# A change to a kernel

A Trainium2 kernel in raw Bass. Each change is traced through the code before it is run; then its result is given, and at the end why.

## The inputs

From the reference program:

~~~python
kernel_name = 'mk_dlrm_tower_d1_rec_r8_466c62'
~~~

The reference program's inputs, by name, type and shape:

~~~text
dense_ctx: float32 [512, 16]
ids: int32 [512, 32]
tbl_0: float32 [125000, 64]
tbl_1: float32 [125000, 64]
tbl_2: float32 [125000, 64]
tbl_3: float32 [1000, 64]
tbl_4: float32 [12500, 64]
tbl_5: float32 [12500, 64]
tbl_6: float32 [1250, 64]
tbl_7: float32 [12500, 64]
tbl_8: float32 [1250, 64]
tbl_9: float32 [1000, 64]
tbl_10: float32 [1000, 64]
tbl_11: float32 [1000, 64]
tbl_12: float32 [12500, 64]
tbl_13: float32 [1250, 64]
tbl_14: float32 [1250, 64]
tbl_15: float32 [1250, 64]
tbl_16: float32 [1000, 64]
tbl_17: float32 [12500, 64]
tbl_18: float32 [12500, 64]
tbl_19: float32 [12500, 64]
tbl_20: float32 [1250, 64]
tbl_21: float32 [1250, 64]
tbl_22: float32 [1250, 64]
tbl_23: float32 [1250, 64]
tbl_24: float32 [1000, 64]
tbl_25: float32 [1250, 64]
tbl_26: float32 [1250, 64]
tbl_27: float32 [1000, 64]
tbl_28: float32 [1000, 64]
tbl_29: float32 [1250, 64]
tbl_30: float32 [1250, 64]
tbl_31: float32 [1250, 64]
W_top1: float32 [208, 512]
b_top1: float32 [512]
W_top2: float32 [512, 256]
b_top2: float32 [256]
W_top3: float32 [256, 1]
L0_rec_w0: float32 [128, 1024]
L0_rec_b0: float32 [128]
L0_rec_w1: float32 [128, 2048]
L0_rec_b1: float32 [128]
~~~

## The kernel

This version passes the check below.

~~~python
from contextlib import ExitStack
import concourse.bass as bass
from concourse import mybir
import numpy as np
F32 = mybir.dt.float32
F32R = mybir.dt.float32r
I32 = mybir.dt.int32
ALU = mybir.AluOpType
ACT = mybir.ActivationFunctionType
AX_X = mybir.AxisListType.X
P = 128
B, F, D = 512, 32, 64
H = 64
NC = B // P
NS = 8
N = NS * D
G = B // NS
GC = P // NS
T = 4
LAST = G - 1
REPEATS = 5
LAYER_2 = "ACBD"
HALF = dict(A=0, C=0, B=1, D=1)
SWAP = dict(A=0, C=1, B=0, D=1)
ZF, ZS = 5, 3
def mode(unit):
    name, g = unit
    if name in "PD":
        return "F"
    if g == LAST and name != "A":
        return "F" if name == "B" else "V"
    if name == "A" and g < 11 and g % 2:
        return "F"
    if name == "C" and g < 11:
        return "P" if g % 2 else "V"
    if name == "C" and g < 43:
        return "V" if g % 3 == 0 else "P"
    return "P"
FIRST_BATCHES = [(0, 0, 12), (0, 12, 12), (0, 24, 6), (0, 30, 2)]
PER_PERIOD = [[3] * 10 + [2], [2] * 16, [2] * 16]
LATER_BATCHES = [(c, sum(PER_PERIOD[c - 1][:i]), n) for c in range(1, NC) for i, n in enumerate(PER_PERIOD[c - 1])]
BATCHES = FIRST_BATCHES + LATER_BATCHES
BATCH_SEMS = 4
STORES = [sum(min(m, REPEATS) for b, _, m in BATCHES if b == c) for c in range(NC)]
def gathered_count(n):
    return 16 * sum(BATCHES[i][2] for i in range(n % BATCH_SEMS, n + 1, BATCH_SEMS))
def batch_of(g):
    return len(FIRST_BATCHES) + g if g < len(LATER_BATCHES) else None
def period(g):
    if g < 0:
        return [("P", 0)]
    return [u for u in [("A", g), ("P", g + 1), ("C", g), ("B", g), ("D", g)] if u[1] < G]
UNITS = [u for g in range(-1, G) for u in period(g)]
WHOLE = [u for u in UNITS if mode(u) == "F"]
SPLIT = [u for u in UNITS if mode(u) != "F"]
LOW = {m: [u for u in SPLIT if mode(u) == m] for m in "PV"}
NTH = {u: i + 1 for i, u in enumerate(UNITS)}
NTH_WHOLE = {u: i + 1 for i, u in enumerate(WHOLE)}
NTH_SPLIT = {u: i + 1 for i, u in enumerate(SPLIT)}
NTH_LOW = {u: i + 1 for m in "PV" for i, u in enumerate(LOW[m])}
WHOLE_NAMES = "PABD"
SPLIT_NAMES = "ACB"
def slot(u):
    return (NTH[u] - 1) % ZF
def split_slot(u):
    return (NTH_SPLIT[u] - 1) % ZS
def closing(g):
    if mode(("B", g)) != "F":
        return ("B", g)
    return ("C", g) if mode(("C", g)) != "F" else ("D", g)
def view(t, offset, dims):
    whole = t[:]
    return bass.AP(tensor=whole.tensor, offset=offset, ap=[list(whole.ap[0])] + [list(d) for d in dims])
def dlrm_tower(nc, dense_ctx, ids, tables, W_top1, b_top1, W_top2, b_top2, W_top3, w0, b0, w1, b1,
               eye, out):
    with ExitStack() as ctx:
        def sb(name, shape, dt=F32):
            return ctx.enter_context(nc.sbuf_tensor(name, shape, dt))
        def ps(name, shape):
            return ctx.enter_context(nc.psum_tensor(name, shape, F32))
        def sem(name):
            return ctx.enter_context(nc.semaphore(name))
        emb = sb("emb", [P, 2, F, D])
        idx = sb("idx", [P, NC, F], I32)
        wh = sb("wh", [P, len(SPLIT_NAMES), T, P], F32R)
        wl = sb("wl", [P, len(SPLIT_NAMES), T, P], F32R)
        wf = sb("wf", [P, len(WHOLE_NAMES), T, P])
        wSf = sb("wSf", [P, P])
        wS = sb("wS", [P, P], F32R)
        ident = sb("ident", [P, P])
        bias0 = sb("bias0", [P, 1])
        bias1 = sb("bias1", [P, 1])
        xs = sb("xs", [P, 3 * T + 2, N])
        zf = sb("zf", [P, ZF, T, N])
        zh = sb("zh", [P, ZS, T, N], F32R)
        zl = sb("zl", [P, ZS, T, N], F32R)
        zS = sb("zS", [P, N], F32R)
        zd = sb("zd", [P, B])
        zsum2 = sb("zsum2", [P, B])
        wt1a = sb("wt1a", [P, B])
        wt1b = sb("wt1b", [P, B])
        wt2 = sb("wt2", [P, 4, 256])
        wt3 = sb("wt3", [P, 2])
        bt1 = sb("bt1", [P, 4])
        bt2 = sb("bt2", [P, 2])
        dense = sb("dense", [P, NC, 16])
        xd = [xs[:, 0:T], xs[:, T:2 * T]]
        xe = xs[:, 2 * T:3 * T]
        x0 = xs[:, 3 * T]
        xt = xs[:, 3 * T + 1]
        xs_flat = xs[:].rearrange("p t n -> p (t n)")
        w0_twice = xs_flat[:, 0:2048]
        w0_ext = xs_flat[:, 2048:4096]
        w1_nat = xs_flat[:, 4096:6144]
        zf_flat = zf[:].rearrange("p a t n -> p (a t n)")
        w1_ext = zf_flat[:, 0:4096]
        sym = zf_flat[:, 4096:4096 + 512]
        sym16 = zf_flat[:, 4608:4608 + 128]
        w1_rot = zf_flat[:, 5120:5120 + 2048]
        emb_flat = emb[:].rearrange("p c f d -> p (c f d)")
        act1 = emb_flat[:, 0:2048].rearrange("p (m n) -> p m n", m=4)
        act2 = emb_flat[:, 2048:3072].rearrange("p (m n) -> p m n", m=2)
        yrow = emb_flat[0:1, 3072:3584]
        py1 = ps("py1", [P, 2, N])
        py2 = ps("py2", [P, 2, N])
        hid = ps("hid", [P, 2, N])
        px0 = ps("px0", [P, N])
        pzS = ps("pzS", [P, N])
        banks = [py1[:, 0], py2[:, 0], py2[:, 1], hid[:, 0], hid[:, 1]]
        top1 = [hid[:, 0], hid[:, 1], px0[:], py1[:, 0]]
        top2 = [pzS[:], py1[:, 1]]
        x_dram = nc.dram_tensor("x_dram", [NC, REPEATS * F, P * D], F32, kind="Internal")
        ids_in, consts_in, cin_in, top_in = sem("ids_in"), sem("consts_in"), sem("cin_in"), sem("top_in")
        gathered = [sem("gathered%d" % i) for i in range(BATCH_SEMS)]
        x_stored = [sem("x_stored%d" % c) for c in range(NC)]
        cleared, w_doubled, w_turned = sem("cleared"), sem("w_doubled"), sem("w_turned")
        w_high, w_low, s_low, dense_turned = sem("w_high"), sem("w_low"), sem("s_low"), sem("dense_turned")
        x0_in, xt_in, xe_in = sem("x0_in"), sem("xt_in"), sem("xe_in")
        xd_in = [sem("xd_in0"), sem("xd_in1")]
        x0_ready = sem("x0_ready")
        mult, hi, used_whole, used_split = sem("mult"), sem("hi"), sem("used_whole"), sem("used_split")
        lo = dict(V=sem("lo_v"), P=sem("lo_p"))
        s_mult, s_hi, s_lo = sem("s_mult"), sem("s_hi"), sem("s_lo")
        y1_ready, straight, swapped = sem("y1_ready"), sem("straight"), sem("swapped")
        dir1_ready, dir2_ready = sem("dir1_ready"), sem("dir2_ready")
        sum1_done, sum2_done = sem("sum1_done"), sem("sum2_done")
        top_mm, top_act = sem("top_mm"), sem("top_act")
        y_ready, y_out = sem("y_ready"), sem("y_out")
        def need_low(eng, u):
            eng.wait_ge(lo[mode(u)], NTH_LOW[u])
        def need_used(eng, u):
            if mode(u) == "F":
                eng.wait_ge(used_whole, NTH_WHOLE[u])
            else:
                eng.wait_ge(used_split, NTH_SPLIT[u])
        block = ctx.enter_context(nc.Block())
        @block.sync
        def _(sp):
            sp.dma_start(idx[:], ids.rearrange("(c p) f -> p c f", p=P)).then_inc(ids_in, 16)
            sp.dma_start(ident[:], eye).then_inc(consts_in, 16)
            sp.dma_start(w0_twice[:, 0:1024], w0).then_inc(cin_in, 16)
            sp.dma_start(w0_twice[:, 1024:2048], w0).then_inc(cin_in, 16)
            sp.dma_start(w1_nat, w1).then_inc(cin_in, 16)
            sp.dma_start(bias0[:], b0.rearrange("(p a) -> p a", a=1)).then_inc(consts_in, 16)
            sp.dma_start(bias1[:], b1.rearrange("(p a) -> p a", a=1)).then_inc(consts_in, 16)
            sp.dma_start(wt1a[H:P, :], W_top1[0:H, :]).then_inc(top_in, 16)
            sp.dma_start(wt1b[:], W_top1[H:H + P, :]).then_inc(top_in, 16)
            sp.dma_start(wt2[:], W_top2.rearrange("(k p) n -> p k n", p=P)).then_inc(top_in, 16)
            sp.dma_start(wt3[:], W_top3.rearrange("(k p) n -> p (k n)", p=P), allow_slow_non_contiguous=True).then_inc(top_in, 16)
            sp.dma_start(bt1[:], b_top1.rearrange("(k p) -> p k", p=P), allow_slow_non_contiguous=True).then_inc(top_in, 16)
            sp.dma_start(bt2[:], b_top2.rearrange("(k p) -> p k", p=P), allow_slow_non_contiguous=True).then_inc(top_in, 16)
            sp.dma_start(dense[:], dense_ctx.rearrange("(c p) n -> p c n", p=P)).then_inc(top_in, 16)
            sp.wait_ge(cleared, 2)
            sp.dma_start(wt1a[0:16, :], W_top1[H + P:H + P + 16, :]).then_inc(top_in, 16)
            def store_batch(n):
                c, f, m = BATCHES[n]
                sp.wait_ge(gathered[n % BATCH_SEMS], gathered_count(n))
                if m < REPEATS:
                    for i in range(m):
                        dst = x_dram[c, f + i:f + i + 1, :]
                        sp.dma_start(bass.AP(tensor=dst.tensor, offset=dst.offset, ap=[[D, P], [F * P * D, REPEATS], [1, D]]),
                                     view(emb, (c % 2 * F + f + i) * D, [[0, REPEATS], [1, D]])).then_inc(x_stored[c], 16)
                else:
                    for i in range(REPEATS):
                        dst = x_dram[c, i * F + f:i * F + f + 1, :]
                        sp.dma_start(bass.AP(tensor=dst.tensor, offset=dst.offset, ap=[[D, P], [P * D, m], [1, D]]),
                                     emb[:, c % 2, f:f + m, :]).then_inc(x_stored[c], 16)
            def rows(k, r):
                return x_dram[k // GC, r:r + 1, N * (k % GC):N * (k % GC) + N]
            def run_of_rows(k, r):
                src = rows(k, r)
                return bass.AP(tensor=src.tensor, offset=src.offset, ap=[[P * D, P], [1, N]])
            def block_rows(k, j, t):
                src = rows(k, 4 * t + j)
                return bass.AP(tensor=src.tensor, offset=src.offset, ap=[[P * D, F], [4 * P * D, T], [1, N]])
            def load_x0(k):
                if k % GC == 0:
                    sp.wait_ge(x_stored[k // GC], 16 * STORES[k // GC])
                if k >= 1:
                    sp.wait_ge(x0_ready, k)
                sp.dma_start(x0, run_of_rows(k, 0)).then_inc(x0_in, 16)
            def load_xt(k):
                if k >= 1:
                    sp.wait_ge(s_mult, k)
                sp.dma_start(xt, run_of_rows(k, 16)).then_inc(xt_in, 16)
            def load_xd(k):
                if k >= 2:
                    sp.wait_ge(mult, NTH["C", k - 2])
                for j in (0, 2, 1, 3):
                    sp.dma_start(xd[k % 2][F * j:F * j + F], block_rows(k, j, 0)).then_inc(xd_in[k % 2], 16)
            def load_xe(k):
                if k >= 1:
                    sp.wait_ge(mult, NTH["D", k - 1])
                for j in (0, 2, 1, 3):
                    sp.dma_start(xe[F * j:F * j + F], block_rows(k, j, T)).then_inc(xe_in, 16)
            for n in range(len(FIRST_BATCHES)):
                store_batch(n)
            sp.wait_ge(w_turned, 6)
            load_x0(0)
            load_xd(0)
            load_xt(0)
            load_xd(1)
            load_x0(1)
            load_xt(1)
            load_xe(0)
            for g in range(G):
                if g + 2 < G:
                    load_x0(g + 2)
                    load_xt(g + 2)
                    load_xd(g + 2)
                if g >= 1 and batch_of(g - 1) is not None:
                    store_batch(batch_of(g - 1))
                if g + 1 < G:
                    load_xe(g + 1)
            sp.wait_ge(y_ready, 1)
            sp.dma_start(out.rearrange("b a -> a b"), yrow).then_inc(y_out, 16)
            sp.wait_ge(y_out, 16)
        @block.gpsimd
        def _(pool):
            pool.wait_ge(ids_in, 16)
            def gather(n, i):
                c, first, m = BATCHES[n]
                if i >= m:
                    return
                f = first + i
                if i == 0 and c >= 2:
                    pool.wait_ge(x_stored[c - 2], 16 * STORES[c - 2])
                if i == 0 and n >= BATCH_SEMS:
                    pool.wait_ge(gathered[n % BATCH_SEMS], gathered_count(n - BATCH_SEMS))
                pool.indirect_dma_start(
                    out=emb[:, c % 2, f, :], out_offset=None, in_=tables[f],
                    in_offset=bass.IndirectOffsetOnAxis(ap=idx[:, c, f:f + 1], axis=0),
                ).then_inc(gathered[n % BATCH_SEMS], 16)
            def low(u):
                if mode(u) != "P":
                    return
                s, q = slot(u), split_slot(u)
                pool.wait_ge(hi, NTH_SPLIT[u])
                pool.tensor_tensor(zl[:, q], zf[:, s], zh[:, q].bitcast(F32), ALU.subtract).then_inc(lo["P"], 1)
            for n, (_, _, m) in enumerate(FIRST_BATCHES):
                for i in range(m):
                    gather(n, i)
            for g in range(G):
                n = batch_of(g)
                low(("A", g))
                if n is not None:
                    gather(n, 0)
                low(("C", g))
                if n is not None:
                    gather(n, 1)
                low(("B", g))
                if n is not None:
                    gather(n, 2)
        @block.scalar
        def _(act):
            for b, name in enumerate("PACBD"):
                act.wait_ge(w_turned, b + 1)
                if name in WHOLE_NAMES:
                    act.activation(wf[:, WHOLE_NAMES.index(name)].rearrange("p t n -> p (t n)"), banks[b], ACT.Copy).then_inc(w_high, 1)
                if name in SPLIT_NAMES:
                    act.activation(wh[:, SPLIT_NAMES.index(name)].rearrange("p t n -> p (t n)"), banks[b], ACT.Copy).then_inc(w_high, 1)
            act.wait_ge(w_turned, 6)
            act.activation(wS[:], pzS[:, 0:P], ACT.Copy).then_inc(w_high, 1)
            act.activation(wSf[:], pzS[:, 0:P], ACT.Copy).then_inc(w_high, 1)
            act.wait_ge(consts_in, 48)
            def copy_x0(k):
                act.wait_ge(x0_in, 16 * (k + 1))
                if k == 0:
                    act.wait_ge(s_low, 3)
                else:
                    act.wait_ge(s_mult, k)
                act.activation(px0[:], x0, ACT.Copy).then_inc(x0_ready, 1)
            def high(u):
                if mode(u) == "F":
                    return
                s, q, i = slot(u), split_slot(u), NTH_SPLIT[u]
                act.wait_ge(mult, NTH[u])
                if i > ZS:
                    act.wait_ge(used_split, i - ZS)
                act.activation(zh[:, q], zf[:, s], ACT.Copy).then_inc(hi, 1)
            def high_s(k):
                act.wait_ge(s_mult, k + 1)
                if k >= 1:
                    act.wait_ge(y1_ready, k)
                act.activation(zS[:], pzS[:], ACT.Copy).then_inc(s_hi, 1)
            def finish_straight(k):
                act.wait_ge(y1_ready, k + 1)
                if k >= 1:
                    act.wait_ge(mult, NTH["B", k - 1])
                else:
                    act.wait_ge(w_low, 3)
                act.activation(hid[0:H, 0], py1[0:H, k % 2], ACT.Relu, bias=bias0[0:H]).then_inc(straight, 1)
                act.activation(hid[H:P, 0], py1[0:H, k % 2], ACT.Relu, bias=bias0[0:H]).then_inc(straight, 1)
            def finish_dir1(k):
                act.activation(py1[H:P, k % 2], py1[H:P, k % 2], ACT.Relu, bias=bias0[H:P]).then_inc(dir1_ready, 1)
            def finish_swapped(k):
                if k >= 1:
                    act.wait_ge(mult, NTH["D", k - 1])
                act.activation(hid[0:F, 1], py1[F:H, k % 2], ACT.Relu, bias=bias0[F:H]).then_inc(swapped, 1)
                act.activation(hid[F:H, 1], py1[0:F, k % 2], ACT.Relu, bias=bias0[0:F]).then_inc(swapped, 1)
                act.wait_ge(swapped, 3 * k + 2)
                act.activation(hid[H:P, 1], hid[0:H, 1], ACT.Copy).then_inc(swapped, 1)
            def finish_2(g):
                need_used(act, closing(g))
                act.activation(py2[:, g % 2], py2[:, g % 2], ACT.Relu, bias=bias1[:]).then_inc(dir2_ready, 1)
            copy_x0(0)
            high_s(0)
            copy_x0(1)
            finish_straight(0)
            finish_dir1(0)
            finish_swapped(0)
            for g in range(G):
                high(("A", g))
                if g + 1 < G:
                    high_s(g + 1)
                    if g + 2 < G:
                        copy_x0(g + 2)
                high(("C", g))
                if g >= 1:
                    finish_2(g - 1)
                high(("B", g))
                if g + 1 < G:
                    finish_straight(g + 1)
                    finish_dir1(g + 1)
                    finish_swapped(g + 1)
            finish_2(LAST)
            for m in range(4):
                act.wait_ge(top_mm, m + 1)
                act.activation(act1[:, m], top1[m], ACT.Relu, bias=bt1[:, m:m + 1]).then_inc(top_act, 1)
            for m in range(2):
                act.wait_ge(top_mm, 4 + m + 1)
                act.activation(act2[:, m], top2[m], ACT.Relu, bias=bt2[:, m:m + 1]).then_inc(top_act, 1)
            act.wait_ge(top_mm, 7)
            act.activation(yrow, py2[0:1, 0], ACT.Copy).then_inc(y_ready, 1)
        @block.vector
        def _(dve):
            dve.memset(wt1a[0:H], 0.0).then_inc(cleared, 1)
            dve.memset(zd[0:H], 0.0).then_inc(cleared, 1)
            dve.wait_ge(cin_in, 48)
            dve.tensor_copy(w0_ext.rearrange("p (h a f) -> p h a f", a=2, f=F),
                            w0_twice[:, 0:1024].rearrange("p (h a f) -> p h a f", a=1, f=F)
                            .to_broadcast([P, F, 2, F])).then_inc(w_doubled, 1)
            dve.tensor_copy(w1_ext.rearrange("p (h a f) -> p h a f", a=2, f=F),
                            w1_nat.rearrange("p (h a f) -> p h a f", a=1, f=F)
                            .to_broadcast([P, H, 2, F])).then_inc(w_doubled, 1)
            dve.wait_ge(w_doubled, 2)
            straight_w = view(xs, 2048, [[1, 16], [2 * F + 1, F]])
            crossed_w = view(xs, 0, [[F, 16], [F + 1, F]])
            dve.tensor_tensor(sym.rearrange("p (r i) -> p r i", i=F), straight_w, crossed_w, ALU.add).then_inc(w_doubled, 1)
            dve.wait_ge(w_doubled, 3)
            dve.tensor_copy(sym[:, 0:F], view(xs, 2048, [[2 * F + 1, F]])).then_inc(w_doubled, 1)
            dve.tensor_copy(sym16.rearrange("p (j i) -> p j i", i=F),
                            view(xs, 2048 + 16, [[0, 4], [2 * F + 1, F]])).then_inc(w_doubled, 1)
            for half in range(2):
                for swap in range(2):
                    for u in range(2):
                        group = w1_rot[:, 512 * (2 * half + swap):512 * (2 * half + swap) + 512]
                        dve.tensor_copy(group.rearrange("p (s u i) -> p s u i", u=2, i=F)[:, :, u],
                                        view(zf, F * (u ^ swap) * 2 * F + 16 * half + u, [[2, 8], [2 * F + 1, F]])
                                        ).then_inc(w_doubled, 1)
            done = 0
            for b, name in enumerate("PACBD"):
                done += (name in WHOLE_NAMES) + (name in SPLIT_NAMES)
                if name in SPLIT_NAMES:
                    q = SPLIT_NAMES.index(name)
                    dve.wait_ge(w_high, done)
                    dve.tensor_tensor(wl[:, q].rearrange("p t n -> p (t n)"), banks[b],
                                      wh[:, q].rearrange("p t n -> p (t n)").bitcast(F32), ALU.subtract).then_inc(w_low, 1)
            dve.wait_ge(w_high, done + 2)
            dve.tensor_tensor(wS[32:64], wSf[32:64], wS[32:64].bitcast(F32), ALU.subtract).then_inc(s_low, 1)
            dve.tensor_tensor(wS[96:128], wSf[96:128], wS[96:128].bitcast(F32), ALU.subtract).then_inc(s_low, 1)
            dve.wait_ge(dense_turned, 1)
            dve.wait_ge(cleared, 2)
            dve.tensor_copy(zd[0:16], px0[0:16]).then_inc(s_low, 1)
            dve.wait_ge(w_turned, 6)
            def products(u):
                name, g = u
                if NTH[u] > ZF:
                    prev = UNITS[NTH[u] - 1 - ZF]
                    if mode(prev) == "F":
                        need_used(dve, prev)
                    else:
                        need_low(dve, prev)
                if name == "P":
                    dve.wait_ge(xd_in[g % 2], 16 * T * (g // 2 + 1))
                    dve.wait_ge(x0_ready, g + 1)
                    left, right = xd[g % 2], view(px0, 0, [[0, T], [1, N]])
                else:
                    if name == "A":
                        dve.wait_ge(straight, 2 * (g + 1))
                    if name == "C":
                        dve.wait_ge(swapped, 3 * (g + 1))
                    if name == "B":
                        dve.wait_ge(xe_in, 16 * T * (g + 1))
                    left, right = (xe if HALF[name] else xd[g % 2]), view(hid, N * SWAP[name], [[0, T], [1, N]])
                dve.tensor_tensor(zf[:, slot(u)], left, right, ALU.mult).then_inc(mult, 1)
            def products_s(k):
                dve.wait_ge(xt_in, 16 * (k + 1))
                if k >= 1:
                    dve.wait_ge(s_lo, k)
                dve.tensor_tensor(pzS[:], xt, px0[:], ALU.mult).then_inc(s_mult, 1)
            def low_s(k):
                dve.wait_ge(s_hi, k + 1)
                dve.tensor_tensor(zS[H:P], pzS[H:P], zS[H:P].bitcast(F32), ALU.subtract).then_inc(s_lo, 1)
            def low(u):
                if mode(u) != "V":
                    return
                s, q = slot(u), split_slot(u)
                dve.wait_ge(hi, NTH_SPLIT[u])
                dve.tensor_tensor(zl[:, q], zf[:, s], zh[:, q].bitcast(F32), ALU.subtract).then_inc(lo["V"], 1)
            def sum_1(k):
                dve.wait_ge(dir1_ready, k + 1)
                dve.tensor_reduce(zd[H:P, NS * k:NS * k + NS], py1[H:P, k % 2].rearrange("p (b d) -> p b d", d=D),
                                  AX_X, ALU.add).then_inc(sum1_done, 1)
            def sum_2(g):
                dve.wait_ge(dir2_ready, g + 1)
                dve.tensor_reduce(zsum2[:, NS * g:NS * g + NS], py2[:, g % 2].rearrange("p (b d) -> p b d", d=D),
                                  AX_X, ALU.add).then_inc(sum2_done, 1)
            products(("P", 0))
            products_s(0)
            low_s(0)
            for g in range(G):
                products(("A", g))
                if g + 1 < G:
                    products(("P", g + 1))
                    products_s(g + 1)
                sum_1(g)
                products(("C", g))
                if g + 1 < G:
                    low_s(g + 1)
                products(("B", g))
                if g >= 1:
                    sum_2(g - 1)
                low(("C", g))
                products(("D", g))
            sum_2(LAST)
        @block.tensor
        def _(pe):
            pe.wait_ge(consts_in, 48)
            pe.wait_ge(w_doubled, 5 + 8)
            for t in range(T * 5):
                src = sym[:, P * t:P * t + P] if t < T else w1_rot[:, P * (t - T):P * (t - T) + P]
                tr = pe.transpose(banks[t // T][:, P * (t % T):P * (t % T) + P], src, ident[:])
                if t % T == T - 1:
                    tr.then_inc(w_turned, 1)
            pe.transpose(pzS[:, 0:P], sym16, ident[:]).then_inc(w_turned, 1)
            pe.wait_ge(top_in, 16 * 8)
            for c in range(NC):
                tr = pe.transpose(px0[0:16, P * c:P * c + P], dense[:, c, :], ident[:])
            tr.then_inc(dense_turned, 1)
            def bank(u):
                return (py1 if u[0] == "P" else py2)[:, u[1] % 2]
            def main(u):
                name, g = u
                s, y, first = slot(u), bank(u), name in "PA"
                if name == "P" and g >= 2:
                    pe.wait_ge(swapped, 3 * (g - 1))
                    pe.wait_ge(sum1_done, g - 1)
                if name == "A" and g >= 2:
                    pe.wait_ge(sum2_done, g - 1)
                if mode(u) == "F":
                    ends = name != "P" and closing(g) == u
                    w = WHOLE_NAMES.index(name)
                    pe.wait_ge(mult, NTH[u])
                    for h in range(T):
                        mm = pe.matmul(y, wf[:, w, h], zf[:, s, h], start=first and h == 0, stop=ends and h == T - 1)
                    mm.then_inc(used_whole, 1)
                else:
                    q, w = split_slot(u), SPLIT_NAMES.index(name)
                    pe.wait_ge(hi, NTH_SPLIT[u])
                    for h in range(T):
                        pe.matmul(y, wh[:, w, h], zh[:, q, h], start=first and h == 0, stop=False)
                        pe.matmul(y, wl[:, w, h], zh[:, q, h], start=False, stop=False)
            def late(u):
                name, g = u
                if mode(u) == "F":
                    return
                q, w, y, ends = split_slot(u), SPLIT_NAMES.index(name), bank(u), closing(g) == u
                need_low(pe, u)
                for h in range(T):
                    mm = pe.matmul(y, wh[:, w, h], zl[:, q, h], start=False, stop=ends and h == T - 1)
                mm.then_inc(used_split, 1)
            def tail(k):
                pe.wait_ge(s_lo, k + 1)
                pe.matmul(py1[:, k % 2], wS[:], zS[:], start=False, stop=True).then_inc(y1_ready, 1)
            def top_1_begin(m):
                cols = slice(P * m, P * m + P)
                pe.matmul(top1[m], wt1a[:, cols], zd[:], start=True, stop=False)
            def top_1_end(m):
                pe.matmul(top1[m], wt1b[:, P * m:P * m + P], zsum2[:], start=False, stop=True).then_inc(top_mm, 1)
            pe.wait_ge(s_low, 3)
            pe.wait_ge(w_low, 3)
            main(("P", 0))
            tail(0)
            for g in range(G):
                main(("A", g))
                if g >= 1:
                    late(("B", g - 1))
                if g + 1 < G:
                    main(("P", g + 1))
                    tail(g + 1)
                late(("A", g))
                main(("C", g))
                main(("B", g))
                main(("D", g))
                late(("C", g))
            late(("B", LAST))
            pe.wait_ge(mult, len(UNITS))
            pe.wait_ge(sum1_done, G)
            for m in range(4):
                top_1_begin(m)
            pe.wait_ge(sum2_done, G)
            for m in range(4):
                top_1_end(m)
            for m in range(2):
                for k in range(4):
                    if m == 0:
                        pe.wait_ge(top_act, k + 1)
                    mm = pe.matmul(top2[m], wt2[:, k, P * m:P * m + P], act1[:, k], start=k == 0, stop=k == 3)
                mm.then_inc(top_mm, 1)
            for k in range(2):
                pe.wait_ge(top_act, 4 + k + 1)
                mm = pe.matmul(py2[0:1, 0], wt3[:, k:k + 1], act2[:, k], start=k == 0, stop=k == 1)
            mm.then_inc(top_mm, 1)
_SMALL = ["W_top1", "b_top1", "W_top2", "b_top2", "W_top3", "L0_rec_w0", "L0_rec_b0", "L0_rec_w1", "L0_rec_b1"]
_INS = ["dense_ctx", "ids"] + ["tbl_%d" % f for f in range(F)] + _SMALL
def kernel(**inputs):
    import concourse.bacc as _bacc
    from concourse.bass_utils import run_bass_kernel_spmd as _run
    nc = _bacc.Bacc("TRN2", target_bir_lowering=False, num_devices=1)
    arrays, args = {}, {}
    given = {name: np.ascontiguousarray(inputs[name]) for name in _INS}
    given["eye"] = np.eye(P, dtype=np.float32)
    for name, a in given.items():
        arrays["in_" + name] = a
        args[name] = nc.dram_tensor("in_" + name, a.shape, mybir.dt.from_np(a.dtype), kind="ExternalInput").ap()
    out = nc.dram_tensor("out_0", (B, 1), F32, kind="ExternalOutput").ap()
    dlrm_tower(nc, args["dense_ctx"], args["ids"], [args["tbl_%d" % f] for f in range(F)],
               *[args[name] for name in _SMALL], args["eye"], out)
    r = _run(nc, [arrays], core_ids=[0])
    return r.results[0]["out_0"]
~~~

## The check

Each version is built for the chip and then run in the instruction-level simulator with its race detector on. The run must end, and the outputs must be finite and agree with the reference within bounds. A version can fail by a data race, a semaphore race, a deadlock, NaN or inf, wrong values, a read of memory that it has not written, or a refusal by the build. The simulator fills memory that was never written with NaN and refuses most reads of bytes that still belong to an earlier tile.

## Change 1, to the kernel above

~~~diff
--- before.py
+++ after.py
@@ -18,14 +18,14 @@
 GC = P // NS
 T = 4
 LAST = G - 1
-REPEATS = 5
+REPEATS = 2
 LAYER_2 = "ACBD"
 HALF = dict(A=0, C=0, B=1, D=1)
 SWAP = dict(A=0, C=1, B=0, D=1)
 ZF, ZS = 5, 3
 def mode(unit):
     name, g = unit
-    if name in "PD":
+    if name in "PD" or unit == ("A", 0):
         return "F"
     if g == LAST and name != "A":
         return "F" if name == "B" else "V"
@@ -68,9 +68,9 @@
     if mode(("B", g)) != "F":
         return ("B", g)
     return ("C", g) if mode(("C", g)) != "F" else ("D", g)
-def view(t, offset, dims):
+def view(t, offset, dims, partitions=P):
     whole = t[:]
-    return bass.AP(tensor=whole.tensor, offset=offset, ap=[list(whole.ap[0])] + [list(d) for d in dims])
+    return bass.AP(tensor=whole.tensor, offset=offset, ap=[[whole.ap[0][0], partitions]] + [list(d) for d in dims])
 def dlrm_tower(nc, dense_ctx, ids, tables, W_top1, b_top1, W_top2, b_top2, W_top3, w0, b0, w1, b1,
                eye, out):
     with ExitStack() as ctx:
@@ -95,6 +95,10 @@
         zh = sb("zh", [P, ZS, T, N], F32R)
         zl = sb("zl", [P, ZS, T, N], F32R)
         zS = sb("zS", [P, N], F32R)
+        x32 = sb("x32", [F, N])
+        x0_first = sb("x0_first", [P, N])
+        turns = sb("turns", [F, 2 * F])
+        spreads = sb("spreads", [F, T + 2, P])
         zd = sb("zd", [P, B])
         zsum2 = sb("zsum2", [P, B])
         wt1a = sb("wt1a", [P, B])
@@ -129,15 +133,20 @@
         banks = [py1[:, 0], py2[:, 0], py2[:, 1], hid[:, 0], hid[:, 1]]
         top1 = [hid[:, 0], hid[:, 1], px0[:], py1[:, 0]]
         top2 = [pzS[:], py1[:, 1]]
+        xd_first = [py2[:, 0], py2[:, 1], hid[:, 0], hid[:, 1]]
+        xt_first = py1[:, 1]
         x_dram = nc.dram_tensor("x_dram", [NC, REPEATS * F, P * D], F32, kind="Internal")
-        ids_in, consts_in, cin_in, top_in = sem("ids_in"), sem("consts_in"), sem("cin_in"), sem("top_in")
+        ids_in, consts_in, top_in = sem("ids_in"), sem("consts_in"), sem("top_in")
+        w0_in, w1_in = sem("w0_in"), sem("w1_in")
         gathered = [sem("gathered%d" % i) for i in range(BATCH_SEMS)]
         x_stored = [sem("x_stored%d" % c) for c in range(NC)]
-        cleared, w_doubled, w_turned = sem("cleared"), sem("w_doubled"), sem("w_turned")
+        cleared, w0_doubled, w1_doubled, w_turned = sem("cleared"), sem("w0_doubled"), sem("w1_doubled"), sem("w_turned")
         w_high, w_low, s_low, dense_turned = sem("w_high"), sem("w_low"), sem("s_low"), sem("dense_turned")
         x0_in, xt_in, xe_in = sem("x0_in"), sem("xt_in"), sem("xe_in")
         xd_in = [sem("xd_in0"), sem("xd_in1")]
         x0_ready = sem("x0_ready")
+        turns_ready, x32_in, x_spread = sem("turns_ready"), sem("x32_in"), sem("x_spread")
+        x0_first_ready, first_tiles = sem("x0_first_ready"), sem("first_tiles")
         mult, hi, used_whole, used_split = sem("mult"), sem("hi"), sem("used_whole"), sem("used_split")
         lo = dict(V=sem("lo_v"), P=sem("lo_p"))
         s_mult, s_hi, s_lo = sem("s_mult"), sem("s_hi"), sem("s_lo")
@@ -158,9 +167,9 @@
         def _(sp):
             sp.dma_start(idx[:], ids.rearrange("(c p) f -> p c f", p=P)).then_inc(ids_in, 16)
             sp.dma_start(ident[:], eye).then_inc(consts_in, 16)
-            sp.dma_start(w0_twice[:, 0:1024], w0).then_inc(cin_in, 16)
-            sp.dma_start(w0_twice[:, 1024:2048], w0).then_inc(cin_in, 16)
-            sp.dma_start(w1_nat, w1).then_inc(cin_in, 16)
+            sp.dma_start(w0_twice[:, 0:1024], w0).then_inc(w0_in, 16)
+            sp.dma_start(w0_twice[:, 1024:2048], w0).then_inc(w0_in, 16)
+            sp.dma_start(w1_nat, w1).then_inc(w1_in, 16)
             sp.dma_start(bias0[:], b0.rearrange("(p a) -> p a", a=1)).then_inc(consts_in, 16)
             sp.dma_start(bias1[:], b1.rearrange("(p a) -> p a", a=1)).then_inc(consts_in, 16)
             sp.dma_start(wt1a[H:P, :], W_top1[0:H, :]).then_inc(top_in, 16)
@@ -189,20 +198,22 @@
                 return x_dram[k // GC, r:r + 1, N * (k % GC):N * (k % GC) + N]
             def run_of_rows(k, r):
                 src = rows(k, r)
-                return bass.AP(tensor=src.tensor, offset=src.offset, ap=[[P * D, P], [1, N]])
+                return bass.AP(tensor=src.tensor, offset=src.offset, ap=[[P * D, F], [1, N]])
+            def load_x0(k):
+                if k % GC == 0:
+                    sp.wait_ge(x_stored[k // GC], 16 * STORES[k // GC])
+                if k >= 2:
+                    sp.wait_ge(x0_ready, k - 1)
+                for j in range(4):
+                    sp.dma_start(x0[F * j:F * j + F], run_of_rows(k, 0)).then_inc(x0_in, 16)
+            def load_xt(k):
+                if k >= 2:
+                    sp.wait_ge(s_mult, k)
+                for j in range(4):
+                    sp.dma_start(xt[F * j:F * j + F], run_of_rows(k, 16)).then_inc(xt_in, 16)
             def block_rows(k, j, t):
                 src = rows(k, 4 * t + j)
                 return bass.AP(tensor=src.tensor, offset=src.offset, ap=[[P * D, F], [4 * P * D, T], [1, N]])
-            def load_x0(k):
-                if k % GC == 0:
-                    sp.wait_ge(x_stored[k // GC], 16 * STORES[k // GC])
-                if k >= 1:
-                    sp.wait_ge(x0_ready, k)
-                sp.dma_start(x0, run_of_rows(k, 0)).then_inc(x0_in, 16)
-            def load_xt(k):
-                if k >= 1:
-                    sp.wait_ge(s_mult, k)
-                sp.dma_start(xt, run_of_rows(k, 16)).then_inc(xt_in, 16)
             def load_xd(k):
                 if k >= 2:
                     sp.wait_ge(mult, NTH["C", k - 2])
@@ -216,17 +227,19 @@
             for n in range(len(FIRST_BATCHES)):
                 store_batch(n)
             sp.wait_ge(w_turned, 6)
-            load_x0(0)
+            sp.wait_ge(x_stored[0], 16 * STORES[0])
             load_xd(0)
-            load_xt(0)
+            load_x0(1)
             load_xd(1)
-            load_x0(1)
             load_xt(1)
             load_xe(0)
+            load_x0(2)
             for g in range(G):
                 if g + 2 < G:
-                    load_x0(g + 2)
                     load_xt(g + 2)
+                if g + 3 < G:
+                    load_x0(g + 3)
+                if g + 2 < G:
                     load_xd(g + 2)
                 if g >= 1 and batch_of(g - 1) is not None:
                     store_batch(batch_of(g - 1))
@@ -273,6 +286,24 @@
                     gather(n, 2)
         @block.scalar
         def _(act):
+            act.wait_ge(consts_in, 16)
+            act.activation(turns[:].rearrange("p (a f) -> p a f", a=2), view(ident, 0, [[0, 2], [1, F]], F), ACT.Copy).then_inc(turns_ready, 1)
+            act.wait_ge(turns_ready, 1)
+            for n, (first, step) in enumerate([(0, 0)] + [(4 * t, 1) for t in range(T)] + [(16, 0)]):
+                act.activation(spreads[:, n].rearrange("p (j i) -> p j i", i=F), view(turns, first, [[step, 4], [1, F]], F),
+                               ACT.Copy).then_inc(turns_ready, 1)
+            act.wait_ge(w1_in, 16)
+            act.activation(w1_ext.rearrange("p (h a f) -> p h a f", a=2, f=F),
+                           w1_nat.rearrange("p (h a f) -> p h a f", a=1, f=F)
+                           .to_broadcast([P, H, 2, F]), ACT.Copy).then_inc(w1_doubled, 1)
+            act.wait_ge(w1_doubled, 1)
+            for half in range(2):
+                for swap in range(2):
+                    for u in range(2):
+                        group = w1_rot[:, 512 * (2 * half + swap):512 * (2 * half + swap) + 512]
+                        act.activation(group.rearrange("p (s u i) -> p s u i", u=2, i=F)[:, :, u],
+                                       view(zf, F * (u ^ swap) * 2 * F + 16 * half + u, [[2, 8], [2 * F + 1, F]]),
+                                       ACT.Copy).then_inc(w1_doubled, 1)
             for b, name in enumerate("PACBD"):
                 act.wait_ge(w_turned, b + 1)
                 if name in WHOLE_NAMES:
@@ -283,12 +314,18 @@
             act.activation(wS[:], pzS[:, 0:P], ACT.Copy).then_inc(w_high, 1)
             act.activation(wSf[:], pzS[:, 0:P], ACT.Copy).then_inc(w_high, 1)
             act.wait_ge(consts_in, 48)
+            def load_x32(n):
+                c, f, m = BATCHES[n]
+                act.wait_ge(gathered[n % BATCH_SEMS], gathered_count(n))
+                if m < NS:
+                    for i in range(f, f + m):
+                        act.dma_start(x32[i:i + 1, :], emb[0:NS, c, i, :]).then_inc(x32_in, 16)
+                else:
+                    for b in range(NS):
+                        act.dma_start(x32[f:f + m, D * b:D * b + D], emb[b:b + 1, c, f:f + m, :]).then_inc(x32_in, 16)
             def copy_x0(k):
-                act.wait_ge(x0_in, 16 * (k + 1))
-                if k == 0:
-                    act.wait_ge(s_low, 3)
-                else:
-                    act.wait_ge(s_mult, k)
+                act.wait_ge(x0_in, 64 * k)
+                act.wait_ge(s_mult, k)
                 act.activation(px0[:], x0, ACT.Copy).then_inc(x0_ready, 1)
             def high(u):
                 if mode(u) == "F":
@@ -323,7 +360,10 @@
             def finish_2(g):
                 need_used(act, closing(g))
                 act.activation(py2[:, g % 2], py2[:, g % 2], ACT.Relu, bias=bias1[:]).then_inc(dir2_ready, 1)
-            copy_x0(0)
+            for n in range(len(FIRST_BATCHES)):
+                load_x32(n)
+            act.wait_ge(x_spread, 1)
+            act.activation(x0_first[:], px0[:], ACT.Copy).then_inc(x0_first_ready, 1)
             high_s(0)
             copy_x0(1)
             finish_straight(0)
@@ -356,28 +396,18 @@
         def _(dve):
             dve.memset(wt1a[0:H], 0.0).then_inc(cleared, 1)
             dve.memset(zd[0:H], 0.0).then_inc(cleared, 1)
-            dve.wait_ge(cin_in, 48)
+            dve.wait_ge(w0_in, 32)
             dve.tensor_copy(w0_ext.rearrange("p (h a f) -> p h a f", a=2, f=F),
                             w0_twice[:, 0:1024].rearrange("p (h a f) -> p h a f", a=1, f=F)
-                            .to_broadcast([P, F, 2, F])).then_inc(w_doubled, 1)
-            dve.tensor_copy(w1_ext.rearrange("p (h a f) -> p h a f", a=2, f=F),
-                            w1_nat.rearrange("p (h a f) -> p h a f", a=1, f=F)
-                            .to_broadcast([P, H, 2, F])).then_inc(w_doubled, 1)
-            dve.wait_ge(w_doubled, 2)
+                            .to_broadcast([P, F, 2, F])).then_inc(w0_doubled, 1)
+            dve.wait_ge(w0_doubled, 1)
             straight_w = view(xs, 2048, [[1, 16], [2 * F + 1, F]])
             crossed_w = view(xs, 0, [[F, 16], [F + 1, F]])
-            dve.tensor_tensor(sym.rearrange("p (r i) -> p r i", i=F), straight_w, crossed_w, ALU.add).then_inc(w_doubled, 1)
-            dve.wait_ge(w_doubled, 3)
-            dve.tensor_copy(sym[:, 0:F], view(xs, 2048, [[2 * F + 1, F]])).then_inc(w_doubled, 1)
+            dve.tensor_tensor(sym.rearrange("p (r i) -> p r i", i=F), straight_w, crossed_w, ALU.add).then_inc(w0_doubled, 1)
+            dve.wait_ge(w0_doubled, 2)
+            dve.tensor_copy(sym[:, 0:F], view(xs, 2048, [[2 * F + 1, F]])).then_inc(w0_doubled, 1)
             dve.tensor_copy(sym16.rearrange("p (j i) -> p j i", i=F),
-                            view(xs, 2048 + 16, [[0, 4], [2 * F + 1, F]])).then_inc(w_doubled, 1)
-            for half in range(2):
-                for swap in range(2):
-                    for u in range(2):
-                        group = w1_rot[:, 512 * (2 * half + swap):512 * (2 * half + swap) + 512]
-                        dve.tensor_copy(group.rearrange("p (s u i) -> p s u i", u=2, i=F)[:, :, u],
-                                        view(zf, F * (u ^ swap) * 2 * F + 16 * half + u, [[2, 8], [2 * F + 1, F]])
-                                        ).then_inc(w_doubled, 1)
+                            view(xs, 2048 + 16, [[0, 4], [2 * F + 1, F]])).then_inc(w0_doubled, 1)
             done = 0
             for b, name in enumerate("PACBD"):
                 done += (name in WHOLE_NAMES) + (name in SPLIT_NAMES)
@@ -401,12 +431,21 @@
                         need_used(dve, prev)
                     else:
                         need_low(dve, prev)
+                if u == ("P", 0):
+                    dve.wait_ge(x0_first_ready, 1)
+                    for t in range(T):
+                        dve.wait_ge(x_spread, t + 2)
+                        part = dve.tensor_tensor(zf[:, slot(u), t], xd_first[t], x0_first[:], ALU.mult)
+                        part.then_inc(mult if t == T - 1 else first_tiles, 1)
+                    return
                 if name == "P":
                     dve.wait_ge(xd_in[g % 2], 16 * T * (g // 2 + 1))
-                    dve.wait_ge(x0_ready, g + 1)
+                    dve.wait_ge(x0_ready, g)
                     left, right = xd[g % 2], view(px0, 0, [[0, T], [1, N]])
                 else:
                     if name == "A":
+                        if g == 0:
+                            dve.wait_ge(xd_in[0], 16 * T)
                         dve.wait_ge(straight, 2 * (g + 1))
                     if name == "C":
                         dve.wait_ge(swapped, 3 * (g + 1))
@@ -415,10 +454,13 @@
                     left, right = (xe if HALF[name] else xd[g % 2]), view(hid, N * SWAP[name], [[0, T], [1, N]])
                 dve.tensor_tensor(zf[:, slot(u)], left, right, ALU.mult).then_inc(mult, 1)
             def products_s(k):
-                dve.wait_ge(xt_in, 16 * (k + 1))
                 if k >= 1:
+                    dve.wait_ge(xt_in, 64 * k)
                     dve.wait_ge(s_lo, k)
-                dve.tensor_tensor(pzS[:], xt, px0[:], ALU.mult).then_inc(s_mult, 1)
+                else:
+                    dve.wait_ge(x_spread, T + 2)
+                left, right = (xt, px0[:]) if k >= 1 else (xt_first, x0_first[:])
+                dve.tensor_tensor(pzS[:], left, right, ALU.mult).then_inc(s_mult, 1)
             def low_s(k):
                 dve.wait_ge(s_hi, k + 1)
                 dve.tensor_tensor(zS[H:P], pzS[H:P], zS[H:P].bitcast(F32), ALU.subtract).then_inc(s_lo, 1)
@@ -441,10 +483,10 @@
             low_s(0)
             for g in range(G):
                 products(("A", g))
+                sum_1(g)
                 if g + 1 < G:
                     products(("P", g + 1))
                     products_s(g + 1)
-                sum_1(g)
                 products(("C", g))
                 if g + 1 < G:
                     low_s(g + 1)
@@ -457,8 +499,10 @@
         @block.tensor
         def _(pe):
             pe.wait_ge(consts_in, 48)
-            pe.wait_ge(w_doubled, 5 + 8)
+            pe.wait_ge(w0_doubled, 4)
             for t in range(T * 5):
+                if t >= T and t % T == 0:
+                    pe.wait_ge(w1_doubled, 1 + 2 * (t // T))
                 src = sym[:, P * t:P * t + P] if t < T else w1_rot[:, P * (t - T):P * (t - T) + P]
                 tr = pe.transpose(banks[t // T][:, P * (t % T):P * (t % T) + P], src, ident[:])
                 if t % T == T - 1:
@@ -481,8 +525,13 @@
                 if mode(u) == "F":
                     ends = name != "P" and closing(g) == u
                     w = WHOLE_NAMES.index(name)
-                    pe.wait_ge(mult, NTH[u])
+                    if u != ("P", 0):
+                        pe.wait_ge(mult, NTH[u])
                     for h in range(T):
+                        if u == ("P", 0) and h < T - 1:
+                            pe.wait_ge(first_tiles, h + 1)
+                        elif u == ("P", 0):
+                            pe.wait_ge(mult, 1)
                         mm = pe.matmul(y, wf[:, w, h], zf[:, s, h], start=first and h == 0, stop=ends and h == T - 1)
                     mm.then_inc(used_whole, 1)
                 else:
@@ -510,8 +559,18 @@
                 pe.matmul(top1[m], wt1b[:, P * m:P * m + P], zsum2[:], start=False, stop=True).then_inc(top_mm, 1)
             pe.wait_ge(s_low, 3)
             pe.wait_ge(w_low, 3)
+            def warm_up(n, bank):
+                for i in range(n):
+                    pe.matmul(bank, wf[:, 0, i % T], wf[:, 1].rearrange("p t n -> p (t n)"), start=True, stop=True)
+            pe.wait_ge(turns_ready, 1 + T + 2)
+            pe.wait_ge(x32_in, 16 * 22)
+            warm_up(2, py1[:, 0])
+            pe.wait_ge(x32_in, 16 * 24)
+            for n, y in enumerate([px0[:]] + xd_first + [xt_first]):
+                pe.matmul(y, spreads[:, n], x32[:], start=True, stop=True).then_inc(x_spread, 1)
             main(("P", 0))
             tail(0)
+            warm_up(3, py1[:, 1])
             for g in range(G):
                 main(("A", g))
                 if g >= 1:
~~~

### Trace

1. Hunks in order.
 - `REPEATS` 5→2 shrinks `x_dram` to 64 rows and changes `STORES`. Unit A0 becomes mode "F". `view` gains a partition count.
 - New SBUF: `x32`, `x0_first`, `turns`, `spreads`. New names over PSUM: `xd_first`, `xt_first`.
 - Semaphores: `cin_in` is split into `w0_in`/`w1_in`, `w_doubled` into `w0_doubled`/`w1_doubled`. New ones are `turns_ready`, `x32_in`, `x_spread`, `x0_first_ready`, `first_tiles`.
 - SP: x0 and xt load as four 32-partition DMAs, in a new order; x0 runs one group further ahead.
 - ScalarE: builds `turns`/`spreads`, takes over the w1 rotation, issues the x32 DMAs, renumbers `copy_x0`.
 - VectorE: P0 comes from PSUM per t; `sum_1` moves earlier.
 - TensorE: stepped waits, spread matmuls, `warm_up`.

2. Do 64 rows suffice? `block_rows` starts at most at row 16+3=19 and takes 32 rows of step 1 plus t up to 12: 19 is xe with `t=T`, whose T dimension steps four rows, so the last row is 19+12+31=62. `run_of_rows(k, 16)` ends at 47. A first batch of 2 now fails `m < REPEATS` and takes the else branch with 2 DMAs; `STORES[0]`=8 matches. Rows are periodic in 32, so four copies of 32 give the former 128. Closed.

3. A0 as "F": `wf` has A, and `late`, `high` and both `low` functions return on it. `NTH_SPLIT` is rebuilt, so C0 is split number 1. A1 (NTH 7) reuses A0's slot through `need_used`, met by `main(("A", 0))`. A0 now first reads `xd[0]`, and `dve.wait_ge(xd_in[0], 16 * T)` is added. Closed.

4. Spread values. `turns[k,c]` = ident[k, c%32]. `spreads[k,32j+i]` for t picks k=(4t+j+i)%32, largest column 12+3+31=46 of 64. This equals `xd`'s layout; first=16 gives xt. `turns_ready` totals 1+6=7, which TensorE awaits. `x32` row i, column 64b+d, is emb[b,0,i,d], matching x_dram columns 0..511. DMAs: 8+8+6+2=24, and 16*24 is awaited before the spreads. Source and destination are shaped [8,64] against [1,512] with equal element counts; the Trainium skill does not say that the builder refuses this.

5. PSUM reuse. The spreads write px0, py2[0,1], hid[0,1] and py1[1] after `s_low` 3 and `w_low` 3; VectorE reached those after `w_high` 9, so the weight copies are finished, and px0's dense copy is the third `s_low`. Could `finish_straight(0)` overwrite hid[0] while VectorE reads it as xd_first[2]? It waits y1_ready 1, and TensorE issued that tail after `pe.wait_ge(mult, 1)`. Could `warm_up(3, py1[:, 1])` overwrite xt_first early? It follows `tail(0)`, which awaits s_lo 1; that follows s_hi 1 and s_mult 1. Both close. Each P0 `tensor_tensor` has one PSUM input, as the Trainium skill's PSUM page requires.

6. zf overlay: P0 writes zf slot 0 over `w1_ext`. VectorE first awaits w_turned 6; TensorE's transposes awaited w1_doubled 3, 5, 7, 9, so ScalarE's reads are over. The groups at count 3 are exactly half 0, swap 0. `w0_doubled` totals 4. Closed.

7. SP order. x0_ready now equals k after `copy_x0(k)`; `load_x0(k)` awaits k-1. At g=0: load_xt(2) awaits s_mult 2, load_x0(3) awaits x0_ready 2 from `copy_x0(2)`, whose load preceded the loop. At g=13 load_x0(16) awaits x_stored[1], stored by g=11; at g=45, x_stored[3] by g=43. The last is load_x0(63) at g=60. The x0_in and xt_in waits find only one group in flight. `sum_1(g)` moved early needs dir1_ready, which ScalarE gives directly after `straight`. No cycle.

8. emb half 0 is read by the x32 DMAs and rewritten for c=2 from pool iteration 11. By then pool has awaited `hi`, behind `mult`, behind `x_spread`, behind x32_in 384. Closed.

9. ScalarE opens with `act.wait_ge(consts_in, 16)` and reads `ident`. Who raises `consts_in`? Three SP DMAs: ident, bias0, bias1, each `then_inc(consts_in, 16)`, with nothing between them but other DMA issues and no SP wait. Does 16 mean ident has landed? The Trainium skill's DMA page says a DMA's increments come from engines finishing independently, that two in-flight DMAs sharing a semaphore can fill each other's count, and that completion is not FIFO per issuer. So 16 can be met with bias0's or bias1's increments while part of `ident` is missing. The earlier code awaited only 48, the whole total. No other ScalarE wait precedes the read of ident.

10. Same pattern again: `pe.wait_ge(x32_in, 16 * 22)` with up to 24 DMAs in flight on one semaphore. Different sets of increments reach 352. The warm-up matmuls behind it read only `wf`, so no data depends on it, and 384 guards `x32`; the wait itself is still ambiguous. `w0_in` 32, `w1_in` 16 and `top_in` 128 are totals and carry no such doubt.

11. Forecast. Layout, PSUM reuse, slots and SP order hold. The fault is `consts_in` at 16 of 48, met at ScalarE's first instruction, then x32_in at 352 of 384. Both are waits that different increments can satisfy, present on every schedule as a matter of ordering. The remaining doubt is whether the detector treats DMAs of one queue as ordered, which the Trainium skill contradicts. A semaphore race is expected first; the unguarded read of `ident` could be reported as a data race instead.

Verdict before the run: it fails with a semaphore race (chance of passing: 27 in 100).

### Result

The version failed with a semaphore race.

~~~text
SemaphoreRace: Activation (I-2281) waits for semaphore $101 consts_in >= 16, which can be met by SP (I-53) (incremented it to 16) and also by SP (I-58) (incremented it to 48): on hardware the wait may pass after either.
~~~

## Trying a fix

Step 9 found this: `consts_in >= 16`, ScalarE's wait for `ident`, has no order against the bias DMAs that lift the count to 48. `ident` needs its own semaphore. Step 10's `x32_in` wait at 352 is the same slip, so the last batch's two DMAs get another.

~~~diff
--- before.py
+++ after.py
@@ -138,4 +138,5 @@
         x_dram = nc.dram_tensor("x_dram", [NC, REPEATS * F, P * D], F32, kind="Internal")
         ids_in, consts_in, top_in = sem("ids_in"), sem("consts_in"), sem("top_in")
+        ident_in, x32_last = sem("ident_in"), sem("x32_last")
         w0_in, w1_in = sem("w0_in"), sem("w1_in")
         gathered = [sem("gathered%d" % i) for i in range(BATCH_SEMS)]
@@ -167,5 +168,5 @@
         def _(sp):
             sp.dma_start(idx[:], ids.rearrange("(c p) f -> p c f", p=P)).then_inc(ids_in, 16)
-            sp.dma_start(ident[:], eye).then_inc(consts_in, 16)
+            sp.dma_start(ident[:], eye).then_inc(ident_in, 16)
             sp.dma_start(w0_twice[:, 0:1024], w0).then_inc(w0_in, 16)
             sp.dma_start(w0_twice[:, 1024:2048], w0).then_inc(w0_in, 16)
@@ -287,5 +288,5 @@
         @block.scalar
         def _(act):
-            act.wait_ge(consts_in, 16)
+            act.wait_ge(ident_in, 16)
             act.activation(turns[:].rearrange("p (a f) -> p a f", a=2), view(ident, 0, [[0, 2], [1, F]], F), ACT.Copy).then_inc(turns_ready, 1)
             act.wait_ge(turns_ready, 1)
@@ -314,5 +315,5 @@
             act.activation(wS[:], pzS[:, 0:P], ACT.Copy).then_inc(w_high, 1)
             act.activation(wSf[:], pzS[:, 0:P], ACT.Copy).then_inc(w_high, 1)
-            act.wait_ge(consts_in, 48)
+            act.wait_ge(consts_in, 32)
             def load_x32(n):
                 c, f, m = BATCHES[n]
@@ -320,5 +321,5 @@
                 if m < NS:
                     for i in range(f, f + m):
-                        act.dma_start(x32[i:i + 1, :], emb[0:NS, c, i, :]).then_inc(x32_in, 16)
+                        act.dma_start(x32[i:i + 1, :], emb[0:NS, c, i, :]).then_inc(x32_in if n < len(FIRST_BATCHES) - 1 else x32_last, 16)
                 else:
                     for b in range(NS):
@@ -499,5 +500,5 @@
         @block.tensor
         def _(pe):
-            pe.wait_ge(consts_in, 48)
+            pe.wait_ge(ident_in, 16)
             pe.wait_ge(w0_doubled, 4)
             for t in range(T * 5):
@@ -566,5 +567,5 @@
             pe.wait_ge(x32_in, 16 * 22)
             warm_up(2, py1[:, 0])
-            pe.wait_ge(x32_in, 16 * 24)
+            pe.wait_ge(x32_last, 16 * 2)
             for n, y in enumerate([px0[:]] + xd_first + [xt_first]):
                 pe.matmul(y, spreads[:, n], x32[:], start=True, stop=True).then_inc(x_spread, 1)
~~~

Each patched wait now asks for its semaphore's whole total: 16 for `ident`, 32 for the biases, 352 for 8+8+6 loads of `x32` and 32 for the last two. TensorE reads only `ident` of the constants, and it passes both `x32` waits before the spreads. Two more semaphores are a small cost. The main risk is a second fault that the first report hid, in the reused PSUM banks or the new load order; the trace closed those, which favours a pass. Chance of passing: 80 in 100.

The patched version passed the check.

The pass confirms that the separate semaphore for `ident` cures the race, with no overlap given up: ScalarE can still start before the biases have landed, and TensorE's first wait no longer counts them. The `x32_last` split keeps the early warm-up, but no run tested that hunk alone, so the pass does not show that it was needed. The patched version was not run on a chip.

## Why change 1 failed

The Trainium skill's DMA page gives the rule: a DMA's engines finish independently, and DMAs in flight on one semaphore can fill each other's count. Five engines done with all three DMAs give 15, and one more increment gives 16, while others still owe `ident` rows. A run on a chip could read stale rows too (not run). Before the change, both `consts_in` waits asked for the full total.

The trace in hindsight. The forecast of step 11 was right: a semaphore race came first. Step 9 decided it. Step 5 is loose in one point: only `s_low` comes after `w_high` 9, while `w_low` can reach 3 after `w_high` 6. Its conclusion stands, since TensorE awaits both.

Step 10's second wait, 352 of a possible 384 on `x32_in`, was not reported; the run named one wait. In the patched version 352 is the whole total of `x32_in`. As step 10 says, the data was guarded by the later wait for 384.

The result settles step 11's doubt for these DMAs: the checker did not let their shared queue stand as an order between their increments. The pass answers step 4's doubt about the [8,64] to [1,512] shapes, since those DMAs remain.

To carry over. When several DMAs share a semaphore, compare a wait's threshold with every increment that can be in flight. An increment that the wait does not count is safe when it is ordered after the wait, or after the increments that the wait counts. Otherwise a partial count names no particular DMA, and one needed early can be given its own semaphore or be separated from the rest by a wait.
